# A change to a kernel

A Trainium2 kernel in raw Bass. Each change is traced through the code before it is run; then its result is given, and at the end why.

## The inputs

From the reference program:

~~~python
kernel_name = 'mk_dlrm_tower_d1_rec_r8_5eaf27'
~~~

The reference program's inputs, by name, type and shape:

~~~text
r_dense_x: float32 [2048, 128]
ids: int32 [2048, 26]
tbl_0: float32 [125000, 128]
tbl_1: float32 [1000, 128]
tbl_2: float32 [1000, 128]
tbl_3: float32 [12500, 128]
tbl_4: float32 [12500, 128]
tbl_5: float32 [1000, 128]
tbl_6: float32 [1250, 128]
tbl_7: float32 [1000, 128]
tbl_8: float32 [1000, 128]
tbl_9: float32 [1250, 128]
tbl_10: float32 [1000, 128]
tbl_11: float32 [1000, 128]
tbl_12: float32 [12500, 128]
tbl_13: float32 [12500, 128]
tbl_14: float32 [1250, 128]
tbl_15: float32 [1250, 128]
tbl_16: float32 [1000, 128]
tbl_17: float32 [1250, 128]
tbl_18: float32 [12500, 128]
tbl_19: float32 [12500, 128]
tbl_20: float32 [1000, 128]
tbl_21: float32 [1250, 128]
tbl_22: float32 [1250, 128]
tbl_23: float32 [1250, 128]
tbl_24: float32 [1250, 128]
tbl_25: float32 [12500, 128]
W_top1: float32 [479, 512]
b_top1: float32 [512]
W_top2: float32 [512, 256]
b_top2: float32 [256]
W_top3: float32 [256, 1]
~~~

## The kernel

This version passes the check below. Parts that the changes do not touch are left out, as marked.

~~~python
import concourse.bass as bass
from concourse import mybir
from contextlib import ExitStack
import itertools
def dlrm_tower(nc, dense, ids, tables, w1, b1, w2, b2, w3, out):
    fp32, f32r = mybir.dt.float32, mybir.dt.float32r
    fp16, i32, u8 = mybir.dt.float16, mybir.dt.int32, mybir.dt.uint8
    ALU = mybir.AluOpType
    ACT = mybir.ActivationFunctionType
    P = 128
    B, D = dense.shape
    NF = len(tables)
    F = NF + 1
    FP = 32
    TILES = B // P
    SUPER = TILES // 2
    SB = 2 * P
    N1, N2 = w1.shape[1], w2.shape[1]
    PAIRS = F * (F - 1) // 2
    ZC = 3
    ZB = 3
    ZN = [F - 1 - i for i in range(0, F - 1, ZB)]
    ZAT = [ZB * sum(ZN[:b]) for b in range(len(ZN))]
# ... lines 24 to 29 stand in the diff
    GATHERED = [f for group in GROUPS for f in group if f != NF]
    SLOTS = GATHERED + [NF]
    ROW_BATCH, ROW_BYTES = 16, 4 * D
    BY_ROW, BY_ROW_TILES = 9, [(2, 0), (3, 0), (4, 1), (5, 1), (7, 0)]
    BATCHES = [3, 3, 4] * 4 + [0, 0]
    def by_row(s, t, f):
        return f == BY_ROW and (s, t) in BY_ROW_TILES
    DENSE_GROUP = [NF in group for group in GROUPS].index(True)
    ROW_GROUP = [BY_ROW in group for group in GROUPS].index(True)
    PARTS = [[0, 1, 2], [3], [4], [5]]
    def gathers_of(s, t, part):
        return [f for g in PARTS[part] for f in GROUPS[g] if f != NF and not by_row(s, t, f)]
    def gathers_until(s, t, part):
        return sum(len(gathers_of(u, t, part)) for u in range(s + 1))
    DENSE_SLOT = SLOTS.index(NF)
    NG, NO = len(GATHERED), len(ONEHOT)
# ... lines 46 to 51 left out
    AT = [sum(len(x) for x in LOOKUPS[:g]) for g in range(NL)]
    HOTS = 3
    HALF = NO // 2
    assert AT[NL // 2] == HALF
    RING = 3
    assert (SUPER - 2) % RING == 0
# ... lines 58 to 61 left out
    W1Z_RUNS = []
    row = 0
    for i in range(F - 1):
        at, left = ZAT[i // ZB] + i % ZB * ZN[i // ZB], F - 1 - i
        while left:
            n = min(left, ZK - at % ZK)
            W1Z_RUNS.append((at // ZK, at % ZK, row, n))
            at, row, left = at + n, row + n, left - n
    PIECES = []
    for c in range(ZC):
        stop = next(b + 1 for b in range(len(ZN)) if ZAT[b] + ZB * ZN[b] >= (c + 1) * ZK)
        PIECES.append(range(PIECES[-1].stop if PIECES else 0, stop))
    GP = 8
    QG = QUADS // GP
    GW, GC = 3 * FP + F, F - 1
    assert QG * 4 * GC <= 512
    assert sorted(ONEHOT + SLOTS) == list(range(F)) and all(tables[f].shape[0] == ROWS for f in ONEHOT)
    ROWT = [[("rows", t, g) for g in range(len(GROUPS))] for t in range(2)]
    PER, FILLS = 2 * len(GROUPS), 3
    assert PER % FILLS == 0
# ... lines 82 to 85 left out
    with ctx:
        def sb(name, shape, dt):
            return ctx.enter_context(nc.sbuf_tensor(name, shape, dt))
        def pb(name, shape, dt):
            return ctx.enter_context(nc.psum_tensor(name, shape, dt))
        def sem(name):
            return ctx.enter_context(nc.semaphore(name))
        gather_ids = sb("gather_ids", [P, TILES, NF], i32)
        ids_rows = sb("ids_rows", [P, SB], fp16)
        row_ids = sb("row_ids", [SUPER * NT, 2, P], i32)
        rows_by_row = sb("rows_by_row", [P, 2, D], fp32)
        minus_row = sb("minus_row", [P, 1], fp32)
        first_copy = sb("first_copy", [P, 1], fp32)
        ident = sb("ident", [P, P], fp32)
        ident16 = sb("ident16", [P, P], fp16)
        ident_r = sb("ident_r", [P, P], f32r)
        table_hi = sb("table_hi", [RP, NO, CH, D], f32r)
        table_lo = sb("table_lo", [RP, NO, CH, D], f32r)
        ids_all = sb("ids_all", [P, NL, 2, SB], fp16)
        onehot = sb("onehot", [RP, HOTS, CH // 2, SB], f32r)
        rows = sb("rows", [P, 2, NG + 1, D], fp32)
        features = sb("features", [P, RING, P, FP], fp32)
        slots_flat = [features[:, i].rearrange("p c f -> p (c f)") for i in range(RING)]
        ids_half = slots_flat[0][:, 0:SB // 2].bitcast(fp16).rearrange("p (t k) -> p t k", t=2)[:, :, 0:SUPER * NT]
        scratch = sb("scratch", [P, RING * SB + 2 * ZC * ZK], fp32)
        denseT = scratch[:, 0:RING * SB].rearrange("p (r n) -> p r n", r=RING)
# ... lines 112 to 123 stand in the diff
        rows1 = rows[:, 1].rearrange("p g d -> p (g d)")
        ROWS_PLACES, SLOT_PLACES = 2, P * FP // (CH * D)
        table_raw = ([place(rows1, n) for n in range(ROWS_PLACES)]
                     + [place(slots_flat[2], n) for n in range(SLOT_PLACES)]
# ... lines 128 to 140 stand in the diff
        fillp = [pb(f"fillp{i}", [P, 512], fp32) for i in range(2)] + [gramp[0]]
        mlpp = pb("mlpp", [P, 2, 512], fp32)
        idsp = mlpp[0:SUPER * NT, 0, 0:P].bitcast(fp16)
        hi_copy = mlpp[0:RP, :, :]
        zp = [mlpp[0:ZK, 1, 0:ZC * P], gramp[1][0:ZK, 0:ZC * P]]
# ... lines 146 to 153 stand in the diff
        last_zp = [gramp[1][0:ZK, 0:P], gramp[0][0:ZK, 0:P], gramp[1][0:ZK, P:2 * P]]
        gather_ids_loaded = sem("gather_ids_loaded")
        table_loaded = [sem(f"table_loaded{k}") for k in range(NO)]
# ... lines 157 to 162 stand in the diff
        out_stored = sem("out_stored")
        zeroed = sem("zeroed")
        ids_rows_zeroed = sem("ids_rows_zeroed")
        ident_made = sem("ident_made")
        ident16_made = sem("ident16_made")
        ident_r_made = sem("ident_r_made")
        ids_cast = sem("ids_cast")
        ids_transposed = sem("ids_transposed")
        ids_ready = sem("ids_ready")
        hi_ready = sem("hi_ready")
        hi_copied = sem("hi_copied")
        lo_ready = sem("lo_ready")
        w1z_hi_ready = sem("w1z_hi_ready")
        w1z_lo_ready = sem("w1z_lo_ready")
        z_filled = sem("z_filled")
        zT_hi_ready = sem("zT_hi_ready")
        zT_lo_ready = sem("zT_lo_ready")
        pads_zeroed = [sem(f"pads_zeroed{i}") for i in range(RING)]
        onehot_built = sem("onehot_built")
        looked_up = sem("looked_up")
        lookup_drained = sem("lookup_drained")
        rows_numbered = sem("rows_numbered")
        bank_filled = [sem(f"bank_filled{i}") for i in range(FILLS)]
        bank_drained = [sem(f"bank_drained{i}") for i in range(FILLS)]
        gram_filled = sem("gram_filled")
        gram_drained = sem("gram_drained")
        gram_turned = sem("gram_turned")
# ... lines 190 to 195 stand in the diff
        row_ids_ready = sem("row_ids_ready")
        rows_by_row_loaded = [sem(f"rows_by_row_loaded{i}") for i in range(2)]
        ids_spread = [sem(f"ids_spread{i}") for i in range(2)]
        ids_shifted = sem("ids_shifted")
        y_ready = sem("y_ready")
        grams_zeroed = sem("grams_zeroed")
        gram_drained_dve = sem("gram_drained_dve")
        w1z_joined = sem("w1z_joined")
        zT_ready = sem("zT_ready")
        last_turned = sem("last_turned")
        last_packed = sem("last_packed")
        last_z_filled = sem("last_z_filled")
# ... lines 208 to 213 stand in the diff
        def ids_half_of(half):
            return ids_all[0:RP, half * NL // 2:(half + 1) * NL // 2].rearrange("p g j c -> p (g j) c")
        def spreads_until(s):
            return sum(1 + first_tile(u % RING) for u in range(1, s + 1))
        def last_tile(s, t):
            return s * 2 + t == TILES - 1
        def gram_bank(s, t, g):
# ... lines 221 to 226 stand in the diff
            return bank
        def wait_drained(eng, s, name):
            bank, count = fill_of(s, name)
            eng.wait_ge(bank_drained[bank], count)
        def run_of(fs):
            return slice(fs[0], fs[-1] + 1, fs[1] - fs[0] if len(fs) > 1 else 1)
        dense_v = dense.rearrange("(p t) d -> p t d", t=TILES)
        @block.sync
        def _(sp):
            ids_v = ids.rearrange("(p t) f -> p t f", t=TILES)
            sp.dma_start(gather_ids[:, :, :], ids_v).then_inc(gather_ids_loaded, 16)
            def load_dense(t, tile):
                sp.dma_start(rows[:, t, DENSE_SLOT, :], dense_v[:, tile, :]).then_inc(dense_loaded[t], 16)
            for k, f in enumerate(ONEHOT):
                rows_v = tables[f].rearrange("(p k) d -> p k d", k=CH)
                if k == ROWS_PLACES:
# ... lines 243 to 248 stand in the diff
                    load_dense(k, k)
            sp.wait_ge(ids_ready, 1)
            sp.dma_start(ids_dram, ids_rows[0:SUPER * NT, :]).then_inc(ids_stored, 16)
            sp.wait_ge(ids_stored, 16)
            def spread_ids(u, half):
                sp.wait_ge(onehot_built, ((u - 1) * NO + (half + 1) * HALF) * 2)
                row = ids_dram[u * NT + half * HALF:u * NT + (half + 1) * HALF, :]
                if first_tile(u % RING) == 0:
                    sp.dma_start(ids_half_of(half), bass.AP(row.tensor, row.offset, [[0, RP], [SB, HALF], [1, SB]])).then_inc(ids_spread[half], 16)
                else:
                    for t in range(2):
                        sp.dma_start(ids_half_of(half)[:, :, (1 - t) * P:(2 - t) * P],
                                     bass.AP(row.tensor, row.offset + t * P, [[0, RP], [SB, HALF], [1, P]])).then_inc(ids_spread[half], 16)
            spread_ids(1, 0)
# ... lines 263 to 275 stand in the diff
                if n >= 2:
                    before, at = BY_ROW_TILES[n - 2]
                    wait_drained(sp, before, ROWT[at][ROW_GROUP])
                k = s * NT + NO
                _, places = nc.values_load_multi_w_load_instructions(
                    row_ids[k:k + 1, t, c:c + ROW_BATCH], engines=[mybir.EngineType.SP],
                    min_val=0, max_val=(tables[BY_ROW].shape[0] - 1) * ROW_BYTES,
                    skip_runtime_bounds_check_because="row numbers lie within their table")
                for j, place in enumerate(places):
                    sp.dma_start(rows_by_row[c + j:c + j + 1, n % 2, :].bitcast(u8),
                                 by_row_bytes[bass.ds(place, ROW_BYTES)].unsqueeze(0)).then_inc(rows_by_row_loaded[n % 2], 16)
            batches = iter(range(len(BY_ROW_TILES) * (P // ROW_BATCH)))
            by_row_bytes = tables[BY_ROW].rearrange("v d -> (v d)").bitcast(u8)
            sp.wait_ge(row_ids_ready, 1)
            for s in range(1, SUPER):
# ... lines 291 to 296 stand in the diff
                        spread_ids(s + 1, t)
            assert next(batches, None) is None
# ... lines 299 to 305 stand in the diff
            pool.wait_ge(zeroed, 1)
            pool.affine_select(out=ident[:, :], in_=ident[:, :], compare_op=ALU.not_equal, fill=1.0,
                               base=0, pattern=[[-1, P]], channel_multiplier=1).then_inc(ident_made, 1)
            pool.iota(minus_row[:, :], [[0, 1]], base=0, channel_multiplier=-CH,
                      allow_small_or_imprecise_dtypes=True).then_inc(rows_numbered, 1)
            pool.wait_ge(gather_ids_loaded, 16)
            def gather(t, s):
                pool.sem_inc(gather_begun, 1)
                for part in range(len(PARTS)):
                    for f in gathers_of(s, t, part):
                        pool.indirect_dma_start(
                            rows[:, t, SLOTS.index(f), :], None, tables[f],
                            bass.IndirectOffsetOnAxis(ap=gather_ids[:, s * 2 + t, f:f + 1], axis=0)).then_inc(rows_gathered[t][part], 16)
            gather(0, 0)
            pool.wait_ge(lo_ready, ROWS_PLACES)
            gather(1, 0)
# ... lines 322 to 326 left out
        def _(pe):
# ... lines 328 to 332 left out
            def ids_fill(it, s, g):
                bank = open_fill(it, ("ids", g))
                for j in range(len(LOOKUPS[g])):
                    row = ident16[:, bass.ds(s * NT + AT[g] + j, 1)].to_broadcast([P, P])
                    last = pe.matmul(fillp[bank][:, j * SB:(j + 1) * SB], row, ids_rows[:, :], start=True, stop=True)
                last.then_inc(bank_filled[bank], 1)
            def lookup_part(s, k, n):
                g = max(x for x in range(NL) if AT[x] <= k)
                j, half = k - AT[g], n // 2
                m = (s * NO + k) * 2 + half
# ... lines 343 to 347 left out
                if first and half == 0:
                    pe.wait_ge((hi_ready, lo_ready)[n % 2], k + 1)
                table = (table_hi, table_lo)[n % 2]
                for c in range(CH // 2):
                    last = pe.matmul(lookp[g % 2][:, j * SB:(j + 1) * SB], table[:, k, half * CH // 2 + c, :],
# ... lines 353 to 372 left out
            def rows_fill(s, t, g):
                bank = open_fill(s, ("rows", t, g))
                if fillp[bank] is gramp[0] and s + t > 0:
# ... lines 376 to 389 left out
            def z_fill(s, t):
                pe.wait_ge(z_packed, s * 2 + t + 1)
                for c in range(ZC):
                    last = pe.transpose(z_bank(s, t)[:, c * P:(c + 1) * P], z[:, t, c * ZK:(c + 1) * ZK], ident[:, :])
# ... lines 394 to 398 left out
            def gram(s, phase, t, groups):
                for g in groups:
# ... lines 401 to 407 left out
                        pe.wait_ge(gram_drained, (s * 2 + t) * GP)
                    bank = gram_bank(s, t, g)
                    for q in range(QG):
                        at = 4 * (g * QG + q)
                        quad = features[:, slot(phase, t), at:at + 4, :]
                        last = pe.matmul(bank[0:GW, q * 4 * GC:(q + 1) * 4 * GC],
                                         quad.rearrange("d j f -> d (j f)")[:, 0:GW], quad[:, :, 0:GC],
                                         start=True, stop=True)
                    last.then_inc(gram_filled, 1)
            def units(n):
                return mlpp[:, n // 2, n % 2 * SB:(n % 2 + 1) * SB]
            def layer1_dense(phase, half):
                for n in (2 * half, 2 * half + 1):
                    pe.matmul(units(n), w1d[:, n * P:(n + 1) * P], denseT[:, phase, :],
                              start=(n % 2 == 0), stop=False, skip_group_check=True)
# ... lines 423 to 438 stand in the diff
                for n in (2 * half, 2 * half + 1):
                    pe.matmul(tile_unit(t, n), w1d[:, n * P:(n + 1) * P], denseT[:, phase, t * P:(t + 1) * P],
                              start=(n % 2 == 0), stop=False, skip_group_check=True)
            def first_tile_layer1(n):
                t = 0
                if n == 0:
# ... lines 445 to 451 stand in the diff
            def last_z_fill(c):
                pe.wait_ge(last_packed, c + 1)
                if c == 2:
                    pe.wait_ge(last_zT_ready, 1)
                pe.transpose(last_zp[c], z[:, 1, c * ZK:(c + 1) * ZK], ident[:, :]).then_inc(last_z_filled, 1)
            def last_layer1(half, chunks):
                for c in chunks:
# ... lines 459 to 465 stand in the diff
            def tile_layer2(t, half):
                if t == 0 and half == 0:
                    pe.wait_ge(gram_drained_dve, GP // 2)
# ... lines 469 to 480 stand in the diff
                for g in range(1, GP):
                    gram(s, phase, t, (g,))
                    for k, n in parts[2 * (g - 1):2 * g if g < GP - 1 else len(parts)]:
                        lookup_part(s + 1, k, n)
            def superblock(s, phase):
                mlp = s > 0
                ahead = s < SUPER - 1
                if mlp:
                    before = (phase - 1) % RING
                    rows_fill(s, 0, 0)
                    rows_fill(s, 0, 1)
                    layer1_dense(before, 0)
                    rows_fill(s, 0, 2)
                    z_fill(s - 1, 1)
                    for g in (3, 4, 5):
                        rows_fill(s, 0, g)
                    pe.wait_ge(zT_lo_ready, s * 2 - 1)
                    layer1_dense(before, 1)
                    pe.wait_ge(zT_lo_ready, s * 2)
                    for n in range(N1 // P):
# ... lines 501 to 545 left out
                if mlp:
                    layer2(s - 1, 0, 0)
                rows_fill(s, 1, 2)
                if mlp:
                    layer2(s - 1, 0, 1)
                rows_fill(s, 1, 3)
                if mlp:
# ... lines 553 to 555 left out
                if mlp:
# ... lines 557 to 560 left out
                if mlp:
# ... lines 562 to 582 left out
            pe.wait_ge(w1z_hi_ready, ZC)
            pe.wait_ge(w1z_lo_ready, ZC)
            pe.wait_ge(weights_loaded, WEIGHTS)
# ... lines 586 to 588 left out
        def _(act):
            def copy(o, i):
                return act.activation(o, i, ACT.Copy)
            def drain_rows(s, phase, t, g):
# ... lines 593 to 596 left out
                def copy_rows(fs):
                    if run_of(fs).step > 1 or len(fs) == 1:
                        return copy(dst[:, run_of(fs)], src[:, 0:len(fs)])
                    return copy(dst.rearrange("d f j q -> d j q f")[:, :, :, run_of(fs)],
                                src[:, 0:len(fs)].rearrange("d f j q -> d j q f"))
                if NF in fs:
                    copy_rows(fs)
                    at = fs.index(NF) * P
                    last = copy(denseT[:, phase, t * P:(t + 1) * P], fillp[bank][:, at:at + P])
# ... lines 606 to 608 left out
            def drain_gram(s, t, g):
                act.wait_ge(gram_filled, s * (2 * GP) + GP * t + g + 1)
                if s + t + g == 0:
                    act.wait_ge(grams_zeroed, 1)
                for j in range(4):
                    at = slice(FP * j, FP * j + F)
                    src = gram_bank(s, t, g)[at, 0:QG * 4 * GC].rearrange("f (q c) -> f c q", q=QG)
                    last = copy(grams[at, 0:GC, g * QG:(g + 1) * QG], src[:, j * GC:(j + 1) * GC])
                last.then_inc(gram_drained, 1)
            def drain_ids(it, g):
                bank = wait_filled(act, it, ("ids", g))
                n = len(LOOKUPS[g]) * SB
                act.activation(ids_all[:, g].rearrange("p j c -> p (j c)")[:, 0:n], fillp[bank][:, 0:n], ACT.Identity,
                               bias=minus_row[:, :]).then_inc(bank_drained[bank], 1)
            def drain_lookup(s, phase, g):
                act.wait_ge(looked_up, (s * NO + AT[g] + len(LOOKUPS[g])) * 2)
                a, b = sorted((slot(phase, 0), slot(phase, 1)))
                dst = features[:, a:b + 1:b - a][:, :, :, run_of(LOOKUPS[g])]
                n = len(LOOKUPS[g])
# ... lines 628 to 654 stand in the diff
                for g in groups:
# ... lines 656 to 661 stand in the diff
                after = (phase + 1) % RING
                if mlp:
                    for g in range(3):
                        drain_rows(s, phase, 0, g)
                    high_z(s - 1, 1)
                    for g in (3, 4, 5):
                        drain_rows(s, phase, 0, g)
                    relu1(s - 1, 0)
                    relu1(s - 1, 1)
                drain_grams(s, 0, range(GP))
                if ahead:
                    drain_lookup(s + 1, after, 0)
                    drain_lookup(s + 1, after, 1)
                for g in range(4):
                    drain_rows(s, phase, 1, g)
                if not ahead:
                    copy_z(s, 0)
                drain_rows(s, phase, 1, 4)
                drain_rows(s, phase, 1, 5)
                if not ahead:
                    tile_relu1(0, 0)
                if ahead:
                    high_z(s, 0)
                    drain_grams(s, 1, range(0, 6))
                    drain_lookup(s + 1, after, 2)
                    drain_grams(s, 1, range(6, GP))
                    drain_lookup(s + 1, after, 3)
                else:
                    drain_grams(s, 1, range(0, GP, 2))
# ... lines 691 to 697 stand in the diff
            copy(first_copy[:, :], minus_row[:, :])
            act.wait_ge(ids_transposed, 1)
            act.wait_ge(ids_rows_zeroed, 1)
            copy(ids_rows[0:SUPER * NT, :].rearrange("k (t q j) -> k t j q", j=4, q=QUADS),
                 idsp.rearrange("k (t j q) -> k t j q", j=4, q=QUADS)).then_inc(ids_ready, 1)
            for k in range(NO):
                act.wait_ge(table_loaded[k], 32)
                copy(table_hi[:, k], table_raw[k]).then_inc(hi_ready, 1)
                if k in AT:
                    drain_ids(0, AT.index(k))
                if k == 0:
                    act.activation(row_ids[:, :, :], idsp.rearrange("k (t c) -> k t c", t=2), ACT.Copy,
                                   scale=float(ROW_BYTES)).then_inc(row_ids_ready, 1)
                if k in (3, 5):
                    drain_lookup(0, 0, k // 2 - 1)
            drain_lookup(0, 0, NL - 2)
            for g in range(len(GROUPS)):
# ... lines 715 to 720 stand in the diff
                superblock(s, s % RING)
        @block.vector
        def _(dve):
            def build(s, k):
                g = max(x for x in range(NL) if AT[x] <= k)
                j = k - AT[g]
                if s == 0:
                    if j == 0:
                        wait_drained(dve, 0, ("ids", g))
                elif k % HALF == 0:
                    dve.wait_ge(ids_spread[k // HALF], spreads_until(s) * 16)
                    numbers = ids_half_of(k // HALF).rearrange("p k c -> p (k c)")
                    dve.tensor_scalar(numbers, numbers, minus_row[0:RP, :], None, ALU.add).then_inc(ids_shifted, 1)
                    dve.wait_ge(ids_shifted, (s - 1) * 2 + k // HALF + 1)
                for half in range(2):
                    m = (s * NO + k) * 2 + half
                    if m >= HOTS:
                        dve.wait_ge(looked_up, m - HOTS + 1)
                    for c in range(CH // 2):
                        last = dve.tensor_scalar(onehot[:, m % HOTS, c, :], ids_all[0:RP, g, j, :],
                                                 float(half * CH // 2 + c), None, ALU.is_equal)
                    last.then_inc(onehot_built, 1)
                    dve.wait_ge(onehot_built, m + 1)
            def turn(columns):
                flat = slice(columns.start * FP, columns.stop * FP)
                return dve.transpose(gramsT[:, :, :].rearrange("p g f -> p (g f)")[:, flat],
                                     grams[:, :, :].rearrange("p g q -> p (g q)")[:, flat])
            def pack_blocks(t, blocks):
                flat = gramsT[:, :, :].rearrange("p g f -> p (g f)")
                for b in blocks:
                    n, at = ZN[b], ZB * b * FP + ZB * b + 1
                    rows_b = bass.AP(flat.tensor, flat.offset + at, [flat.ap[0], [FP + 1, ZB], [1, n]])
# ... lines 753 to 755 left out
                dve.wait_ge(gram_drained, (s * 2 + t + 1) * GP)
                if s + t > 0:
                    dve.wait_ge(z_packed, s * 2 + t)
                turn(range(0, GC)).then_inc(gram_turned, 1)
                dve.wait_ge(gram_turned, s * 2 + t + 1)
                if s > 0:
                    dve.wait_ge(z_filled, s * 2 + t - 1)
                pack_blocks(t, range(len(ZN))).then_inc(z_packed, 1)
            def pack_last():
                dve.wait_ge(gram_drained, (TILES - 1) * GP + GP // 2)
                dve.wait_ge(gram_drained_dve, GP // 2)
                dve.wait_ge(z_packed, TILES - 1)
                dve.wait_ge(z_filled, TILES - 2)
                for c, blocks in enumerate(PIECES):
                    turn(range(blocks.start * ZB, min(blocks.stop * ZB, GC))).then_inc(last_turned, 1)
                    dve.wait_ge(last_turned, c + 1)
# ... lines 772 to 795 stand in the diff
                for j in range(4):
                    at = slice(FP * j, FP * j + F)
                    src = last_gramp[g % len(last_gramp)][at, 0:QG * 4 * GC].rearrange("f (q c) -> f c q", q=QG)
                    last = dve.tensor_copy(grams[at, 0:GC, g * QG:(g + 1) * QG], src[:, j * GC:(j + 1) * GC])
                last.then_inc(gram_drained_dve, 1)
# ... lines 801 to 809 stand in the diff
                if mlp:
# ... lines 811 to 827 stand in the diff
                low_z(s, 0)
                build(s + 1, 5)
                if mlp:
                    layer3(s - 1)
                build(s + 1, 6)
                if not mlp:
                    for c in range(ZC):
                        low_w1z(c)
                build(s + 1, 7)
                pack(s, 1)
            dve.memset(ident[:, :], 0.0).then_inc(zeroed, 1)
            dve.wait_ge(ident_made, 1)
            dve.tensor_copy(ident16[:, :], ident[:, :]).then_inc(ident16_made, 1)
            dve.wait_ge(ident16_made, 1)
            def zero_pads(i):
                dve.memset(features[:, i, :, F:FP], 0.0).then_inc(pads_zeroed[i], 1)
# ... lines 844 to 855 stand in the diff
                if k == 0:
                    dve.wait_ge(hi_ready, 1)
                    high = table_hi[:, 0]
                else:
                    dve.wait_ge(hi_copied, k)
                    high = hi_copy.rearrange("p h (c d) -> p (h c) d", d=D)
                dve.tensor_tensor(table_lo[:, k], table_raw[k], high, ALU.subtract).then_inc(lo_ready, 1)
            dve.wait_ge(ids_transposed, 1)
            zero_pads(0)
            for k in range(NO):
                split(k)
                build(0, k)
            superblock(0)
            for s in range(1, SUPER):
                superblock(s)
_TABLES = [f"tbl_{i}" for i in range(26)]
# ... lines 872 to 888 left out
~~~

## The check

Each version is built for the chip and then run in the instruction-level simulator with its race detector on. The run must end, and the outputs must be finite and agree with the reference within bounds. A version can fail by a data race, a semaphore race, a deadlock, NaN or inf, wrong values, a read of memory that it has not written, or a refusal by the build. The simulator fills memory that was never written with NaN and refuses most reads of bytes that still belong to an earlier tile. The race detector takes semaphore waits and drains, with what follows from them, as order. Queue order serves between TensorE's matmuls and transposes, except in the row-tile case below; on another engine it does not order a compute instruction's write after an earlier compute instruction's read, whatever the distance. It also counts as data races, when nothing orders them, two engines on one PSUM bank and 32-partition quadrant, reads included; two matmuls from different row tiles of one tiling mode into one bank and quadrant; and two Pool instructions in which different Q7 cores both read or both write the same 16 partitions, the cores being counted from each operand's start partition. A wait on an engine's compute instruction covers its earlier compute instructions. Most reads of SBUF or PSUM bytes last written under another tensor's name are refused, padding included.

## Change 1, to the kernel above

~~~diff
--- before.py
+++ after.py
@@ -24,6 +24,10 @@
     ZK = ZB * sum(ZN) // ZC
     assert ZK * ZC == ZB * sum(ZN) and ZK <= P
     QUADS = P // 4
+    def z_rows(c):
+        return slice(0, ZK + (c == 0))
+    ONES = slice(ZK // 32 * 32, ZK + 1)
+    assert ZK < P
     LOOKUPS = [[5, 16], [1, 2], [7, 8], [10, 11]]
     ONEHOT = [f for group in LOOKUPS for f in group]
     GROUPS = [[12, 13, 14, 15], [17, 18, 19, 20], [21, 22, 23, 24], [25, NF], [0, 3, 6, 9], [4]]
@@ -112,12 +116,18 @@
         z = scratch[:, RING * SB:].rearrange("p (t n) -> p t n", t=2)
         gram_sb = sb("gram_sb", [P, 2, F, QUADS], fp32)
         grams, gramsT = gram_sb[:, 0], gram_sb[:, 1]
-        zT_hi = sb("zT_hi", [ZK, ZC, SB], f32r)
-        zT_lo = sb("zT_lo", [ZK, ZC, SB], f32r)
-        h1 = sb("h1", [P, N1 // P, SB], fp32)
-        h2 = sb("h2", [P, 2, N2], fp32)
-        w1z_raw = [h1[0:ZK, 0:2, :].rearrange("p a b -> p (a b)"), h1[0:ZK, 2:4, :].rearrange("p a b -> p (a b)"),
-                   h2[0:ZK, :, :].rearrange("p a b -> p (a b)")]
+        zT_hi = sb("zT_hi", [ZK + 1, ZC, SB], f32r)
+        zT_lo = sb("zT_lo", [ZK + 1, ZC, SB], f32r)
+        h1 = sb("h1", [P, N1 // P, SB], f32r)
+        h1_lo = sb("h1_lo", [P, N1 // P, SB], f32r)
+        w2_hi = sb("w2_hi", [P, N1 // P, N2], f32r)
+        w2_lo = sb("w2_lo", [P, N1 // P, N2], f32r)
+        stage = sb("stage", [P, N1 // P, N2], fp32)
+        head = sb("head", [P, 2, N2], fp32)
+        w3_rows, b2_rows = head[:, 0], head[:, 1]
+        w1z_stage = [stage[:, 0:2, :], stage[:, 2:4, :], head[:, :, :]]
+        w1z_raw = [w1z_stage[c][z_rows(c)].rearrange("p a b -> p (a b)") for c in range(ZC)]
+        w2_raw = stage[:, :, :]
         y = sb("y", [P, TILES], fp32)
         def place(flat, n):
             return flat[0:RP, n * CH * D:(n + 1) * CH * D].rearrange("p (k d) -> p k d", k=CH)
@@ -128,13 +138,9 @@
                      + [place(scratch[:, RING * SB + 2 * ZC * ZK - CH * D:], 0),
                         place(gram_sb[:, :, :, :].rearrange("p a f q -> p (a f q)"), 0)])
         assert len(table_raw) == NO and DENSE_SLOT * D >= ROWS_PLACES * CH * D
-        w1z_hi = sb("w1z_hi", [ZK, ZC, N1], f32r)
-        w1z_lo = sb("w1z_lo", [ZK, ZC, N1], f32r)
+        w1z_hi = sb("w1z_hi", [ZK + 1, ZC, N1], f32r)
+        w1z_lo = sb("w1z_lo", [ZK + 1, ZC, N1], f32r)
         w1d = sb("w1d", [P, N1], fp32)
-        w2_sb = sb("w2_sb", [P, N1 // P, N2], fp32)
-        w3_rows = sb("w3_rows", [P, N2], fp32)
-        b1_sb = sb("b1_sb", [P, N1 // P], fp32)
-        b2_rows = sb("b2_rows", [P, N2], fp32)
         ids_dram = nc.dram_tensor("ids_dram", (SUPER * NT, SB), fp16, kind="Internal").ap()
         lookp = [pb(f"lookp{i}", [P, 512], fp32) for i in range(2)]
         gramp = [pb(f"gramp{i}", [P, 512], fp32) for i in range(2)]
@@ -146,8 +152,8 @@
         def z_bank(s, t):
             return zp[1] if s == SUPER - 1 else zp[t]
         spare = slots_flat[[x for x in range(RING) if x not in (slot((SUPER - 1) % RING, 0), slot((SUPER - 1) % RING, 1))][0]]
-        w1z = spare[0:ZK, 0:ZC * N1].rearrange("p (c n) -> p c n", c=ZC)
-        zT = spare[0:ZK, ZC * N1:ZC * (N1 + SB)].rearrange("p (t c n) -> p t c n", t=2, c=ZC)
+        w1z = spare[0:ZK + 1, 0:ZC * N1].rearrange("p (c n) -> p c n", c=ZC)
+        zT = spare[0:ZK + 1, ZC * N1:ZC * (N1 + SB)].rearrange("p (t c n) -> p t c n", t=2, c=ZC)
         tile_h1p = [lookp, [mlpp[:, 0, :], mlpp[:, 1, :]]]
         tile_h2p = [fillp[0][:, 0:N2], fillp[1][:, 0:N2]]
         last_gramp = [gramp[1], fillp[0], fillp[1], gramp[0]]
@@ -157,6 +163,11 @@
         w1z_loaded = sem("w1z_loaded")
         w1z_zeroed = sem("w1z_zeroed")
         weights_loaded = sem("weights_loaded")
+        w2_loaded = sem("w2_loaded")
+        head_loaded = sem("head_loaded")
+        w2_hi_ready = sem("w2_hi_ready")
+        w2_lo_ready = sem("w2_lo_ready")
+        ones_made = sem("ones_made")
         rows_gathered = [[sem(f"rows_gathered{i}_{part}") for part in range(len(PARTS))] for i in range(2)]
         dense_loaded = [sem(f"dense_loaded{i}") for i in range(2)]
         gather_begun = sem("gather_begun")
@@ -190,6 +201,7 @@
         z_packed = sem("z_packed")
         h1_filled = sem("h1_filled")
         h1_ready = sem("h1_ready")
+        h1_lo_ready = sem("h1_lo_ready")
         h2_filled = sem("h2_filled")
         h2_ready = sem("h2_ready")
         ids_stored = sem("ids_stored")
@@ -208,6 +220,7 @@
         last_zT_ready = sem("last_zT_ready")
         tile_h1_filled = sem("tile_h1_filled")
         tile_h1_ready = sem("tile_h1_ready")
+        tile_h1_lo_ready = sem("tile_h1_lo_ready")
         tile_h2_filled = sem("tile_h2_filled")
         tile_h2_ready = sem("tile_h2_ready")
         block = ctx.enter_context(nc.Block())
@@ -221,6 +234,8 @@
             return last_gramp[g % len(last_gramp)] if last_tile(s, t) else gramp[g % 2]
         def tile_unit(t, n):
             return tile_h1p[t][n // 2][:, n % 2 * P:(n % 2 + 1) * P]
+        def tile_half(t, half):
+            return tile_h1p[t][half][:, 0:2 * P].rearrange("p (n k) -> p n k", n=2)
         def wait_filled(eng, s, name):
             bank, count = fill_of(s, name)
             eng.wait_ge(bank_filled[bank], count)
@@ -243,6 +258,7 @@
                     sp.wait_ge(pads_zeroed[2], 1)
                 elif k == NO - 1:
                     sp.wait_ge(grams_zeroed, 1)
+                    sp.wait_ge(ones_made, 2)
                 sp.dma_start(table_raw[k][0:RS], rows_v[0:RS]).then_inc(table_loaded[k], 16)
                 sp.dma_start(table_raw[k][RS:RP], rows_v[RS:RP]).then_inc(table_loaded[k], 16)
                 if k < 2:
@@ -263,13 +279,9 @@
             sp.wait_ge(w1z_zeroed, 2)
             for c, at, row, n in W1Z_RUNS:
                 sp.dma_start(w1z_raw[c][at:at + n, :], w1[row:row + n, :]).then_inc(w1z_loaded, 16)
+            sp.dma_start(w1z_raw[0][ZK:ZK + 1, :], b1.unsqueeze(0)).then_inc(w1z_loaded, 16)
             spread_ids(1, 1)
             sp.dma_start(w1d[:, :], w1[PAIRS:PAIRS + D, :]).then_inc(weights_loaded, 16)
-            sp.dma_start(w2_sb[:, :, :], w2.rearrange("(c p) n -> p c n", p=P)).then_inc(weights_loaded, 16)
-            sp.dma_start(w3_rows[:, :], bass.AP(w3.tensor, w3.offset, [[0, P], [1, N2]])).then_inc(weights_loaded, 16)
-            sp.dma_start(b1_sb[:, :], b1.rearrange("(c p) -> p c", p=P),
-                         allow_slow_non_contiguous=True).then_inc(weights_loaded, 16)
-            sp.dma_start(b2_rows[:, :], bass.AP(b2.tensor, b2.offset, [[0, P], [1, N2]])).then_inc(weights_loaded, 16)
             def load_rows(batch):
                 n, c = batch // (P // ROW_BATCH), batch % (P // ROW_BATCH) * ROW_BATCH
                 s, t = BY_ROW_TILES[n]
@@ -291,6 +303,11 @@
                 for t in range(2):
                     wait_drained(sp, s - 1, ROWT[t][-1])
                     load_dense(t, s * 2 + t)
+                    if s == 1 and t == 1:
+                        sp.wait_ge(w1z_lo_ready, ZC)
+                        sp.dma_start(w2_raw, w2.rearrange("(c p) n -> p c n", p=P)).then_inc(w2_loaded, 16)
+                        sp.dma_start(w3_rows, bass.AP(w3.tensor, w3.offset, [[0, P], [1, N2]])).then_inc(head_loaded, 16)
+                        sp.dma_start(b2_rows, bass.AP(b2.tensor, b2.offset, [[0, P], [1, N2]])).then_inc(head_loaded, 16)
                     for batch in itertools.islice(batches, BATCHES[2 * (s - 1) + t]):
                         load_rows(batch)
                     if s < SUPER - 1:
@@ -299,7 +316,7 @@
             sp.wait_ge(y_ready, SUPER + 1)
             sp.dma_start(out.rearrange("(p t) o -> p (t o)", t=TILES), y[:, :]).then_inc(out_stored, 16)
             sp.wait_ge(out_stored, 16)
-        WEIGHTS = 5 * 16
+        WEIGHTS = 16
         @block.gpsimd
         def _(pool):
             pool.memset(ids_rows[:, :].bitcast(fp32), 0.0).then_inc(ids_rows_zeroed, 1)
@@ -423,16 +440,20 @@
             def layer1(n):
                 for c in range(ZC):
                     for w, zT in ((w1z_hi, zT_hi), (w1z_hi, zT_lo), (w1z_lo, zT_hi)):
-                        last = pe.matmul(units(n), w[:, c, n * P:(n + 1) * P], zT[:, c, :],
+                        last = pe.matmul(units(n), w[z_rows(c), c, n * P:(n + 1) * P], zT[z_rows(c), c, :],
                                          start=False, stop=(c == ZC - 1 and w is w1z_lo), skip_group_check=True)
                 if n % 2 == 1:
                     last.then_inc(h1_filled, 1)
             def layer2(u, t, half):
+                if u + t + half == 0:
+                    pe.wait_ge(w2_hi_ready, 2)
+                    pe.wait_ge(w2_lo_ready, 1)
+                if t == 0:
+                    pe.wait_ge(h1_lo_ready, u * 2 + half + 1)
                 for c in (2 * half, 2 * half + 1):
-                    if t == 0 and c % 2 == 0:
-                        pe.wait_ge(h1_ready, u * 2 + c // 2 + 1)
-                    last = pe.matmul(mlpp[:, 0, t * N2:(t + 1) * N2], h1[:, c, t * P:(t + 1) * P], w2_sb[:, c, :],
-                                     start=(c == 0), stop=(c == N1 // P - 1))
+                    for h, w in ((h1, w2_hi), (h1, w2_lo), (h1_lo, w2_hi)):
+                        last = pe.matmul(mlpp[:, 0, t * N2:(t + 1) * N2], h[:, c, t * P:(t + 1) * P], w[:, c, :],
+                                         start=(c == 0 and w is w2_hi and h is h1), stop=(c == N1 // P - 1 and h is h1_lo))
                 if t == 1 and half == 1:
                     last.then_inc(h2_filled, 1)
             def tile_dense(phase, t, half):
@@ -445,7 +466,7 @@
                     pe.wait_ge(w1z_joined, 1)
                     pe.wait_ge(zT_ready, 1)
                 for c in range(ZC):
-                    last = pe.matmul(tile_unit(t, n), w1z[:, c, n * P:(n + 1) * P], zT[:, t, c, :],
+                    last = pe.matmul(tile_unit(t, n), w1z[z_rows(c), c, n * P:(n + 1) * P], zT[z_rows(c), t, c, :],
                                      start=False, stop=(c == ZC - 1), skip_group_check=True)
                 if n % 2 == 1:
                     last.then_inc(tile_h1_filled, 1)
@@ -459,7 +480,7 @@
                     if half == 0:
                         pe.wait_ge(last_zT_ready, c + 1)
                     for n in (2 * half, 2 * half + 1):
-                        last = pe.matmul(tile_unit(1, n), w1z[:, c, n * P:(n + 1) * P], zT[:, 1, c, :],
+                        last = pe.matmul(tile_unit(1, n), w1z[z_rows(c), c, n * P:(n + 1) * P], zT[z_rows(c), 1, c, :],
                                          start=False, stop=(c == ZC - 1), skip_group_check=True)
                 if ZC - 1 in chunks:
                     last.then_inc(tile_h1_filled, 1)
@@ -469,12 +490,17 @@
                     pe.wait_ge(gram_drained, (TILES - 1) * GP + GP // 2)
                 pe.wait_ge(tile_h1_ready, t * 2 + half + 1)
                 for c in (2 * half, 2 * half + 1):
-                    last = pe.matmul(tile_h2p[t], h1[:, c, t * P:(t + 1) * P], w2_sb[:, c, :],
-                                     start=(c == 0), stop=(c == N1 // P - 1))
+                    for w in (w2_hi, w2_lo):
+                        pe.matmul(tile_h2p[t], h1[:, c, t * P:(t + 1) * P], w[:, c, :],
+                                  start=(c == 0 and w is w2_hi), stop=False)
+                pe.wait_ge(tile_h1_lo_ready, t * 2 + half + 1)
+                for c in (2 * half, 2 * half + 1):
+                    last = pe.matmul(tile_h2p[t], h1_lo[:, c, t * P:(t + 1) * P], w2_hi[:, c, :],
+                                     start=False, stop=(c == N1 // P - 1))
                 if half == 1:
                     last.then_inc(tile_h2_filled, 1)
             def next_layer1(u):
-                pe.wait_ge(h2_ready, u + 1)
+                pe.wait_ge(y_ready, u + 1)
             def gram_beside_lookups(s, phase, t):
                 parts = [(k, n) for k in range(t * NO // 2, (t + 1) * NO // 2) for n in range(4)]
                 gram(s, phase, t, (0,))
@@ -628,27 +654,29 @@
                 copy(dst, lookp[g % 2][:, 0:n * SB].rearrange("d (f t c) -> d t c f", f=n, t=2)).then_inc(lookup_drained, 1)
             def high_z(s, t):
                 act.wait_ge(z_filled, s * 2 + t + 1)
-                copy(zT_hi[:, :, t * P:(t + 1) * P],
+                copy(zT_hi[0:ZK, :, t * P:(t + 1) * P],
                      zp[t].rearrange("k (c n) -> k c n", c=ZC)).then_inc(zT_hi_ready, 1)
             def copy_z(s, t):
                 act.wait_ge(z_filled, s * 2 + t + 1)
-                copy(zT[:, t], z_bank(s, t).rearrange("k (c n) -> k c n", c=ZC)).then_inc(zT_ready, 1)
+                act.wait_ge(w1z_joined, 1)
+                copy(zT[0:ZK, t], z_bank(s, t).rearrange("k (c n) -> k c n", c=ZC)).then_inc(zT_ready, 1)
             def tile_relu1(t, half):
                 act.wait_ge(tile_h1_filled, t * 2 + half + 1)
-                for n in (2 * half, 2 * half + 1):
-                    last = act.activation(h1[:, n, t * P:(t + 1) * P], tile_unit(t, n),
-                                          ACT.Relu, bias=b1_sb[:, n:n + 1])
-                last.then_inc(tile_h1_ready, 1)
+                act.activation(h1[:, 2 * half:2 * half + 2, t * P:(t + 1) * P], tile_half(t, half),
+                               ACT.Relu).then_inc(tile_h1_ready, 1)
             def relu1(u, half):
                 act.wait_ge(h1_filled, u * 2 + half + 1)
-                for n in (2 * half, 2 * half + 1):
-                    last = act.activation(h1[:, n, :], mlpp[:, half, n % 2 * SB:(n % 2 + 1) * SB],
-                                          ACT.Relu, bias=b1_sb[:, n:n + 1])
-                last.then_inc(h1_ready, 1)
+                act.activation(h1[:, 2 * half:2 * half + 2, :], mlpp[:, half, :].rearrange("p (n k) -> p n k", n=2),
+                               ACT.Relu).then_inc(h1_ready, 1)
             def high_w1z(c):
                 if c == 0:
-                    act.wait_ge(w1z_loaded, 16 * len(W1Z_RUNS))
-                copy(w1z_hi[:, c], w1z_raw[c]).then_inc(w1z_hi_ready, 1)
+                    act.wait_ge(w1z_loaded, 16 * (len(W1Z_RUNS) + 1))
+                copy(w1z_hi[z_rows(c), c], w1z_raw[c]).then_inc(w1z_hi_ready, 1)
+            def high_w2(half):
+                if half == 0:
+                    act.wait_ge(w2_loaded, 16)
+                at = slice(2 * half, 2 * half + 2)
+                copy(w2_hi[:, at], w2_raw[:, at]).then_inc(w2_hi_ready, 1)
             def drain_grams(s, t, groups):
                 if groups[0] == 0 and s + t > 0:
                     act.wait_ge(gram_turned, s * 2 + t)
@@ -656,6 +684,8 @@
                     drain_gram(s, t, g)
                     if s == 0 and t == 1 and g < ZC:
                         high_w1z(g)
+                    if s == 1 and t == 0 and g < 2:
+                        high_w2(g)
             def superblock(s, phase):
                 mlp = s > 0
                 ahead = s < SUPER - 1
@@ -691,7 +721,7 @@
                     tile_relu1(0, 1)
                     for c in range(ZC):
                         act.wait_ge(last_z_filled, c + 1)
-                        copy(zT[:, 1, c, :], last_zp[c]).then_inc(last_zT_ready, 1)
+                        copy(zT[0:ZK, 1, c, :], last_zp[c]).then_inc(last_zT_ready, 1)
                     tile_relu1(1, 0)
                     tile_relu1(1, 1)
             act.wait_ge(rows_numbered, 1)
@@ -715,6 +745,7 @@
                 drain_rows(0, 0, 0, g)
             drain_lookup(0, 0, NL - 1)
             act.wait_ge(lo_ready, NO)
+            act.wait_ge(ones_made, 2)
             superblock(0, 0)
             act.wait_ge(w1z_lo_ready, ZC)
             for s in range(1, SUPER):
@@ -772,24 +803,41 @@
                     pack_blocks(1, blocks).then_inc(last_packed, 1)
             def low_z(s, t):
                 dve.wait_ge(zT_hi_ready, s * 2 + t + 1)
-                dve.tensor_tensor(zT_lo[:, :, t * P:(t + 1) * P], zp[t].rearrange("k (c n) -> k c n", c=ZC),
-                                  zT_hi[:, :, t * P:(t + 1) * P], ALU.subtract).then_inc(zT_lo_ready, 1)
+                dve.tensor_tensor(zT_lo[0:ZK, :, t * P:(t + 1) * P], zp[t].rearrange("k (c n) -> k c n", c=ZC),
+                                  zT_hi[0:ZK, :, t * P:(t + 1) * P], ALU.subtract).then_inc(zT_lo_ready, 1)
+            def low_h1(u, half):
+                dve.wait_ge(h1_ready, u * 2 + half + 1)
+                at = slice(2 * half, 2 * half + 2)
+                dve.scalar_tensor_tensor(h1_lo[:, at, :], mlpp[:, half, :].rearrange("p (n k) -> p n k", n=2), 0.0,
+                                         h1[:, at, :], ALU.max, ALU.subtract).then_inc(h1_lo_ready, 1)
+            def tile_low_h1(t, half):
+                dve.wait_ge(tile_h1_ready, t * 2 + half + 1)
+                at = slice(2 * half, 2 * half + 2)
+                dve.scalar_tensor_tensor(h1_lo[:, at, t * P:(t + 1) * P], tile_half(t, half), 0.0,
+                                         h1[:, at, t * P:(t + 1) * P], ALU.max, ALU.subtract).then_inc(tile_h1_lo_ready, 1)
             def layer3(u):
                 dve.wait_ge(h2_filled, u + 1)
-                bias = bass.AP(b2_rows[:, :].tensor, b2_rows[:, :].offset, [b2_rows[:, :].ap[0], [0, 2], [1, N2]])
-                dve.tensor_tensor(h2[:, :, :], mlpp[:, 0, :].rearrange("p (t n) -> p t n", t=2), bias,
-                                  ALU.add).then_inc(h2_ready, 1)
+                if u == 0:
+                    dve.wait_ge(head_loaded, 2 * 16)
+                bias = bass.AP(b2_rows.tensor, b2_rows.offset, [b2_rows.ap[0], [0, 2], [1, N2]])
+                h2 = mlpp[:, 0, :].rearrange("p (t n) -> p t n", t=2)
+                dve.tensor_tensor(h2, h2, bias, ALU.add).then_inc(h2_ready, 1)
                 dve.wait_ge(h2_ready, u + 1)
                 for t in range(2):
-                    last = dve.scalar_tensor_tensor(h2[:, t, :], h2[:, t, :], 0.0, w3_rows[:, :], ALU.max, ALU.mult,
+                    last = dve.scalar_tensor_tensor(h2[:, t, :], h2[:, t, :], 0.0, w3_rows, ALU.max, ALU.mult,
                                                     accum_out=y[:, bass.ds(u * 2 + t, 1)])
                 last.then_inc(y_ready, 1)
             def low_w1z(c):
                 dve.wait_ge(w1z_hi_ready, c + 1)
-                dve.tensor_tensor(w1z_lo[:, c], w1z_raw[c], w1z_hi[:, c], ALU.subtract).then_inc(w1z_lo_ready, 1)
+                dve.tensor_tensor(w1z_lo[z_rows(c), c], w1z_raw[c], w1z_hi[z_rows(c), c],
+                                  ALU.subtract).then_inc(w1z_lo_ready, 1)
+            def low_w2():
+                dve.wait_ge(w2_hi_ready, 2)
+                dve.tensor_tensor(w2_lo[:, :, :], w2_raw, w2_hi[:, :, :], ALU.subtract).then_inc(w2_lo_ready, 1)
             def join_w1z():
+                dve.memset(zT[ONES, :, 0, :], 1.0)
                 for c in range(ZC):
-                    last = dve.tensor_tensor(w1z[:, c], w1z_hi[:, c], w1z_lo[:, c], ALU.add)
+                    last = dve.tensor_tensor(w1z[z_rows(c), c], w1z_hi[z_rows(c), c], w1z_lo[z_rows(c), c], ALU.add)
                 last.then_inc(w1z_joined, 1)
             def drain_gram(g):
                 dve.wait_ge(gram_filled, (TILES - 1) * GP + g + 1)
@@ -801,9 +849,9 @@
             def tile_layer3(t):
                 dve.wait_ge(y_ready, SUPER - 1 + t)
                 dve.wait_ge(tile_h2_filled, t + 1)
-                dve.tensor_tensor(h2[:, t, :], tile_h2p[t], b2_rows[:, :], ALU.add).then_inc(tile_h2_ready, 1)
+                dve.tensor_tensor(tile_h2p[t], tile_h2p[t], b2_rows, ALU.add).then_inc(tile_h2_ready, 1)
                 dve.wait_ge(tile_h2_ready, t + 1)
-                dve.scalar_tensor_tensor(h2[:, t, :], h2[:, t, :], 0.0, w3_rows[:, :], ALU.max, ALU.mult,
+                dve.scalar_tensor_tensor(tile_h2p[t], tile_h2p[t], 0.0, w3_rows, ALU.max, ALU.mult,
                                          accum_out=y[:, TILES - 2 + t:TILES - 1 + t]).then_inc(y_ready, 1)
             def superblock(s):
                 mlp, ahead = s > 0, s < SUPER - 1
@@ -811,17 +859,28 @@
                     low_z(s - 1, 1)
                 if not ahead:
                     join_w1z()
+                    low_h1(s - 1, 0)
+                    low_h1(s - 1, 1)
                     pack(s, 0)
                     layer3(s - 1)
+                    tile_low_h1(0, 0)
                     for g in range(1, GP, 2):
                         drain_gram(g)
+                    tile_low_h1(0, 1)
                     pack_last()
                     tile_layer3(0)
+                    tile_low_h1(1, 0)
+                    tile_low_h1(1, 1)
                     tile_layer3(1)
                     return
                 build(s + 1, 0)
                 build(s + 1, 1)
+                if mlp:
+                    low_h1(s - 1, 0)
+                    low_h1(s - 1, 1)
                 build(s + 1, 2)
+                if s == 1:
+                    low_w2()
                 build(s + 1, 3)
                 pack(s, 0)
                 build(s + 1, 4)
@@ -844,12 +903,15 @@
             zero_pads(2)
             dve.memset(gramsT[:, GC, :], 0.0)
             dve.memset(grams[:, :, :], 0.0).then_inc(grams_zeroed, 1)
+            dve.wait_ge(grams_zeroed, 1)
+            dve.tensor_scalar(zT_hi[ONES, 0, :], grams[ONES, :, :].rearrange("p f q -> p (f q)")[:, 0:SB], 1.0, None, ALU.add).then_inc(ones_made, 1)
+            dve.tensor_copy(zT_lo[ONES, 0, :], grams[ONES, :, :].rearrange("p f q -> p (f q)")[:, 0:SB]).then_inc(ones_made, 1)
             dve.wait_ge(gather_ids_loaded, 16)
             for k, f in enumerate(ONEHOT + [BY_ROW]):
                 last = dve.tensor_copy(ids_half[:, :, k::NT], gather_ids[:, :, f].rearrange("p (s t) -> p t s", t=2))
             last.then_inc(ids_cast, 1)
-            dve.memset(h1[:, :, :], 0.0).then_inc(w1z_zeroed, 1)
-            dve.memset(h2[:, :, :], 0.0).then_inc(w1z_zeroed, 1)
+            dve.memset(stage[:, :, :], 0.0).then_inc(w1z_zeroed, 1)
+            dve.memset(w1z_stage[ZC - 1], 0.0).then_inc(w1z_zeroed, 1)
             zero_pads(1)
             dve.tensor_copy(ident_r[:, :], ident[:, :]).then_inc(ident_r_made, 1)
             def split(k):
~~~

### Trace

1. Hunks in diff order.
   - Helpers `z_rows`, `ONES`.
   - Tensors: `zT_hi/lo` and `w1z_hi/lo` gain a row; `h1` becomes f32r; `h1_lo`, `w2_hi`, `w2_lo`, `stage` and `head` are new; `h2`, `w2_sb`, `b1_sb` and the separate `w3_rows`, `b2_rows` go.
   - Spare views `w1z` and `zT` gain a row.
   - Semaphores for w2, head, ones, h1_lo, tile_h1_lo.
   - SP: table load waits `ones_made`; b1 goes into row ZK; w2, w3, b2 load at s=1, t=1.
   - PE: `z_rows` operands, three-product layer 2, `next_layer1` on `y_ready`.
   - ACT: one Relu per half, `high_w2`, new waits.
   - DVE: `low_h1`, `tile_low_h1`, `low_w2`, ones rows, layer 3 in place in PSUM.

2. Shapes. F=27, so `ZN` is 26, 23, ..., 2, summing to 126. ZK = 3*126/3 = 126. `z_rows(0)` is 0:127, the others 0:126. `ONES` is 96:127, a start on a quadrant boundary, 31 partitions. `W1Z_RUNS` keeps `at+n <= 126`, so row 126 belongs to b1 alone.

3. Space. `BATCHES` has 14 entries, so SUPER=8 and TILES=16. D=128, since `w1d` takes D rows on P partitions; CH=8, as `hi_copy` is 1024 wide; N1=512, N2=256. Bytes per partition:
   - gather_ids 1664, ids_rows 512, row_ids 1024, rows_by_row 1024, identities 1280: 5504.
   - tables 65536, ids_all 4096, onehot 12288, rows 19456, features 49152: 156032.
   - scratch 6096, gram_sb 6912, zT pair 6144: 175184.
   - h1 pair 8192, w2 pair 8192, stage 4096, head 2048: 197712.
   - y 64, w1z pair 12288, w1d 2048: 212112, plus two one-column tensors, at most 64 even padded.

   The Trainium skill's SBUF page gives about 208 KiB usable, 212992. It fits by roughly 800 bytes; small hidden constants are the only unknown.

4. Is row 126 of `zT_hi` written before layer 1 reads it? DVE waits `grams_zeroed`, writes `grams + 1.0` to rows 96:127, then zeros to `zT_lo`; `ones_made` reaches 2. ACT waits `ones_made` 2 before `superblock(0, 0)`, so `high_z` rewrites only 96:126 afterwards. `low_z` waits `zT_hi_ready`, hence after both. PE waits `zT_lo_ready`, a later DVE instruction. The source columns 0:256 lie within 27*32=864 zeroed ones, and the table DMA over `gram_sb` waits `ones_made` 2. The bias product is w1z_hi*1 + w1z_hi*0 + w1z_lo*1.

5. Is the b1 load ordered? It follows `sp.wait_ge(w1z_zeroed, 2)` and adds 16; `high_w1z(0)` waits `16 * (len(W1Z_RUNS) + 1)`, the complete total. The count agrees.

6. Can w2 overwrite `stage` too early? SP waits `w1z_lo_ready` 3; each `low_w1z` waited `w1z_hi_ready`, so both readers are done. `head` follows the same wait. Does the wait block a cycle? It needs only superblock 0: before it, `spread_ids(2, 0)` needs `onehot_built` (8+4)*2=24, built by DVE in superblock 0. Both dense loads for s=1 are issued already.

7. `high_w2` runs in s=1, t=0 at g=0 and 1, and waits `w2_loaded` 16. DVE runs `low_w2` after `build(2, 2)`. That build's last half needs three lookups done, which PE reaches within gram g=2's parts; grams 0 and 1 are already filled, and ACT needs no DVE step beyond `gram_turned`. PE waits `w2_hi_ready` 2 and `w2_lo_ready` 1 at the first layer 2. `layer3(0)` waits `head_loaded` 32. No cycle.

8. `low_h1` and PSUM. For u, ACT reads mlpp bank `half` and raises `h1_ready`; DVE then reads that bank. Could layer 2 write bank 0 under it? `pe.wait_ge(h1_lo_ready, u * 2 + half + 1)` at half 0 covers `low_h1(u, 0)`. Bank 1 is next written by `z_fill(s, 0)`, which waits `z_packed`, and `pack(s, 0)` follows `low_h1(s-1, 1)` on DVE. In the last superblock, layer 2 half 1 has waited for it. Meanwhile `relu1(u, 1)` is on the other bank.

   Rewrites of `h1` and `h1_lo` by `relu1` and `low_h1` wait on `h1_filled` of the next u, issued by PE after the layer-2 reads.

9. Does `low_h1` stall a lookup? `build(s+1, 1)` ends with m=3, needing one lookup, and PE issues layer 1 before that lookup. ACT does `relu1` before draining grams. It proceeds.

10. Layer 3 in place. `tensor_tensor(h2, h2, bias)` has one PSUM input, one SBUF input and fp32 PSUM output, legal by the Trainium skill's PSUM page. The scalar ops wait `h2_ready`. The bank stays busy until `y_ready` u+1, exactly what `next_layer1` now waits for; its call sites are left out, but its old purpose was this same bank. `tile_layer3` works on fillp[0] or fillp[1], after `tile_h2_filled`.

11. Layer 2 arithmetic. Start is set only for c=0, `h1` with `w2_hi`; stop at c=3 with `h1_lo`. All operands are f32r. `max(x,0) - h1` is the residual of the rounded Relu, so three products keep the precision. In `tile_layer2`, start is c=0 with `w2_hi`, stop at c=3.

12. `join_w1z` memsets `zT[96:127, :, 0, :]`, spare columns from 1536. Could a gram still read this slot? DVE's preceding `low_z(s-1, 1)` traces through `z_filled`, `z_packed` and `gram_drained` to the grams of s-1; superblock s uses the other two slots. ACT's overwrite now has `act.wait_ge(w1z_joined, 1)`, and later chunk copies follow it on ACT. The PE reads wait `w1z_joined` and `zT_ready`.

13. Last superblock. DVE stands in `tile_low_h1(0, 0)` before draining g=1. Gram g=4 needs ACT's drain of g=0, which already stands behind `tile_relu1(0, 0)`; DVE's drain is first needed at g=5. So no new block there. `tile_low_h1(0, 1)` comes before `pack_last` and needs `tile_relu1(0, 1)`, which ACT issues before the last z copies. PE must fill units 2 and 3 before its first `last_z_fill`; that PE order is left out. `tile_layer2(0)` finds `tile_h1_lo_ready` 2, then `tile_layer3(0)`, then tile 1's residuals.

14. Weighing. No printed line shows a fault. The riskiest access is the DVE read of mlpp beside PE's layer 2, closed by the `h1_lo_ready` wait. Remaining doubt: the hidden PE tail order (a deadlock) and about 800 bytes of space. The forecast is a pass.

Verdict before the run: it passes the check (chance of passing: 80 in 100).

### Result

The version passed the check.

## Why change 1 passed

A near version failed with a data race:

~~~text
RaceCondition: Single-core race (core 0)
WRITE(gram_sb) without proper synchronization with prior op READ(gram_sb) which is DVE instruction #7, but this WRITE is only synchronized with DVE instructions through #5. The current op is SDMA packets on HWDGE queue of SP (qSPDynamicHW) engines 0,1,2,3,4,5,6,7,8,9,10,11,12,13,14,15 (#17 on engine 0).
Prior Instruction I-7158 : DVE TensorCopy out=[dt.float32r@zT_lo_set+73728:[[768, 31], [1, 256]]] in=[dt.float32@gram_sb_set+165888:[[1728, 31], [1, 256]]]  update:S[ones_made]++1
[cut]
~~~

From that version to this one:

~~~diff
--- before.py
+++ after.py
@@ -259,4 +259,5 @@
                 elif k == NO - 1:
                     sp.wait_ge(grams_zeroed, 1)
+                    sp.wait_ge(ones_made, 2)
                 sp.dma_start(table_raw[k][0:RS], rows_v[0:RS]).then_inc(table_loaded[k], 16)
                 sp.dma_start(table_raw[k][RS:RP], rows_v[RS:RP]).then_inc(table_loaded[k], 16)
~~~

The change adds two readers of `gram_sb`. After `grams_zeroed`, DVE builds row 126's constants by reading `grams[ONES, :, :]`: a `tensor_scalar` adds 1.0 into `zT_hi`, and a `tensor_copy` takes the zeros into `zT_lo`. Each increments `ones_made`. The last entry of `table_raw` is a place inside `gram_sb`, so SP's last table DMA overwrites bytes that those two instructions read.

`grams_zeroed` covers only the memset and what DVE did before it, not the two readers that follow. The line that orders them is `sp.wait_ge(ones_made, 2)`, placed before the DMA. The count 2 covers both.

The near version lacked exactly that line. Its message names the pair: the prior read is the DVE TensorCopy I-7158 with `update:S[ones_made]++1`, which reads `gram_sb` from element 165888, that is 96 × 1728, over 31 partitions and 256 columns. The later write is SP's DMA, ordered with DVE only through #5, while the copy is #7. That #5 is the memset behind `grams_zeroed` is likely.

The deciding rule comes from the check and the message: a wait on an engine's compute instruction orders that instruction and its earlier compute instructions, not later ones on that engine.

On a chip. No chip run of this version is shown, and a pass in the simulator leaves that open.

The trace in hindsight. The forecast was right. Step 4 decided it: it saw that the table DMA over `gram_sb` waits `ones_made` 2, the very line whose loss made the near version race. Step 14 ranked another access, the `mlpp` read, as riskiest.

Step 7 is false at "which PE reaches within gram g=2's parts". Each g from 1 to 6 takes two parts, one half of a lookup, so the third half comes with g=3. Gram 3 comes after grams 0 and 1 all the same, so no cycle follows.

Step 13 left the PE tail order open, and step 3 the space. The passing run settles both for the build and the simulator.

To carry over. When a change makes an engine read a buffer that a DMA later overwrites, check that the DMA waits on a semaphore at a count that covers every new reader, as the new reader's own semaphore does here; a wait on the earlier memset of that buffer does not cover them.
